# A change to a kernel

A Trainium2 kernel in raw Bass. Each change is traced through the code before it is run; then its result is given, and at the end why.

## The inputs

From the reference program:

~~~python
kernel_name = 'mk_gnn_resnorm_d4_gnn_r32_5e44c4'
~~~

The reference program's inputs, by name, type and shape:

~~~text
x: float32 [50000, 64]
src: int32 [50000]
dst: int32 [50000]
edge_attr_16: float32 [50000, 16]
edge_attr_64: float32 [50000, 64]
edge_type_3: int32 [50000]
edge_weight: float32 [50000]
node_type_2: int32 [50000]
L0_gnn_We1: float32 [192, 128]
L0_gnn_be1: float32 [128]
L0_gnn_We2: float32 [128, 64]
L0_gnn_be2: float32 [64]
L0_gnn_Wn1: float32 [192, 128]
L0_gnn_bn1: float32 [128]
L0_gnn_Wn2: float32 [128, 64]
L0_gnn_bn2: float32 [64]
L1_gnn_W: float32 [64, 64]
L1_gnn_b: float32 [64]
L2_gnn_W1: float32 [2, 64, 64]
L2_gnn_b1: float32 [2, 64]
L2_gnn_W2: float32 [2, 64, 64]
L2_gnn_b2: float32 [2, 64]
L2_gnn_W3: float32 [2, 64, 64]
L2_gnn_b3: float32 [2, 64]
L2_gnn_W4: float32 [2, 64, 64]
L2_gnn_b4: float32 [2, 64]
L2_gnn_W5: float32 [3, 16, 64]
L2_gnn_b5: float32 [3, 64]
L3_gnn_W: float32 [64, 192]
L3_gnn_b: float32 [64]
~~~

## The kernel

This version passes the check below. Parts that the changes do not touch are left out, as marked.

~~~python
from contextlib import ExitStack, contextmanager
import concourse.bass as bass
from concourse import mybir
P = 128
N = 50000
D = 64
HID = 128
F_EDGE = 16
NODE_TYPES = 2
EDGE_TYPES = 3
TILES = 4
GROUP = TILES * P
GROUPS = 2 * -(-N // (2 * GROUP))
WIDE = 8
WIDE_GROUPS = GROUPS * TILES // WIDE
# ... lines 16 to 18 left out
ROWS = GROUPS * GROUP
# ... lines 20 to 22 left out
EDGE_TILES = ROWS // P
WINDOW_TILES = WIDE + 1
WINDOW = WINDOW_TILES * P
PART_ROWS = 3 * 32
D_RECV = D + 2
# ... lines 28 to 33 left out
i32 = mybir.dt.int32
ALU = mybir.AluOpType
ACT = mybir.ActivationFunctionType
AX = mybir.AxisListType
def linker(engine, sem, it, per_step):
    made = [0]
    def link(ins):
        made[0] += 1
        ins.then_inc(sem, 1)
        engine.wait_ge(sem, it * per_step + made[0])
# ... lines 44 to 49 left out
        self.g, self.h, self.round = it * 2 + k, k % 2, it + k // 2
        self.tiles = bass.ds(self.g * WIDE, WIDE)
# ... lines 52 to 55 left out
def pipeline(engine, step, links=None):
# ... lines 57 to 68 left out
    def __init__(self, engine, sem, per_round, passed=None):
        self.engine, self.sem, self.per_round, self.passed = engine, sem, per_round, passed
        self.it, self.made, self.base = 0, 0, 0
    def link(self, ins):
        ins.then_inc(self.sem, 1)
        self.made += 1
        self.engine.wait_ge(self.sem, self.it * self.per_round + (self.base + self.made))
        if self.passed is not None:
            self.engine.sem_inc(self.passed, 1)
    def enter(self, it):
        self.it, self.base, self.made = it, self.base + self.made, 0
    def leave(self, rounds):
        assert self.made == self.per_round, self.made
        self.it, self.base, self.made = 0, self.base + rounds * self.made, 0
# ... lines 83 to 85 left out
        self.g, self.h, self.round = it * 2 + k, k % 2, it + k // 2
        self.tiles = bass.ds(self.g * WIDE, WIDE)
        self.exists = not fixed or 0 <= k < WIDE_GROUPS
    def at(self, d):
        return Turn(self.it, self.k + d, self.fixed)
def turns(engine, step, links=None, drain=2):
# ... lines 92 to 106 left out
def phase_semaphores(nc, tag, names):
    sems = {n: nc.alloc_semaphore(name=tag + n) for n in names}
    yield sems
    nc.all_engine_barrier()
    nc.clear_and_free_semaphores(list(sems.values()))
    nc.all_engine_barrier()
def over_features(columns):
    return columns.unsqueeze(2).to_broadcast([P, TILES, D])
def build(nc, io):
    with ExitStack() as whole:
        def sb(name, shape, dt=f32):
            return whole.enter_context(nc.sbuf_tensor(name, shape, dt))
# ... lines 119 to 122 left out
        def table(name, width, n=ROWS):
            return nc.dram_tensor(name, (n, width), f32).ap()
# ... lines 125 to 132 left out
        h3_t = table("h3_t", D)
# ... lines 134 to 140 left out
        def wide_group_of(tab, g, width=D):
            return tab.rearrange("(q t) d -> q t d", t=WIDE)[bass.ds(g * P, P), :, 0:width]
        x_all = sb("x_all", [P, WIDE_GROUPS * WIDE, D])
        ident = sb("ident", [P, P])
# ... lines 145 to 153 stand in the diff
        Wn1a, Wn1b, Wn2 = sb("Wn1a", [P, HID]), sb("Wn1b", [P, HID]), sb("Wn2", [HID, D])
        be1, bn1 = sb("be1", [HID, 1]), sb("bn1", [HID, 1])
        be2, bn2 = sb("be2", [P, D]), sb("bn2", [P, D])
        Wconv = sb("Wconv", [D + 1, D])
        W1234 = sb("W1234", [P, 4 * D])
        b1234_parts = sb("b1234_parts", [PART_ROWS, WIDE, 4 * D], bf16)
# ... lines 160 to 166 stand in the diff
        numbers_all = sb("numbers_all", [P, WIDE_GROUPS, 2, WINDOW_TILES])
        index_all = sb("index_all", [P, WIDE_GROUPS, 3, WINDOW_TILES], i32)
        starts = sb("starts", [1, 4 * P], i32)
        sorted_flag = sb("sorted_flag", [1, 1], i32)
        band = sb("band", [P, 3 * P], bf16)
        deg_count = sb("deg_count", [P, WIDE_GROUPS * WIDE, 2])
# ... lines 173 to 178 stand in the diff
        gath_b = [[sem(f"gath_b{h}{t}") for t in range(TILES)] for h in range(2)]
        passed = sem("passed")
        sent_done, recv_done = [sem(f"sent_done{k}") for k in range(2)], sem("recv_done")
        idx_loaded = [sem(f"idx_loaded{h}") for h in range(2)]
        loaded = [sem(f"loaded{h}") for h in range(2)]
        feat_loaded = [sem(f"feat_loaded{h}") for h in range(2)]
# ... lines 185 to 197 left out
        def clear(eng, tab, done):
            flat = fill(tab)
            part = flat.shape[1] // 6
# ... lines 201 to 204 left out
        def edge_buffers(c, tag):
# ... lines 206 to 211 left out
            feat = [eb(f"feat{h}", [P, TILES, F_EDGE]) for h in range(2)]
# ... lines 213 to 220 left out
            msg = eb("msg", [P, TILES, D_RECV])
            typed = eb("typed", [P, TILES, EDGE_TYPES * (F_EDGE + 1)])
# ... lines 223 to 227 left out
            return (idx, cat, side, extra, feat, scat_idx, rows_a, rows_b, idx_f, gidx,
                    same, masked, small, msg, typed, catT, sideT, hiddenT, work, hw)
# ... lines 230 to 240 stand in the diff
                (be2, io["be2"].unsqueeze(0).to_broadcast([P, D])),
                (bn2, io["bn2"].unsqueeze(0).to_broadcast([P, D])),
                (Wconv[0:D, :], io["W_conv"]), (Wconv[D:D + 1, :], io["b_conv"].unsqueeze(0)),
                *[(Wsign_rows[:, :, copy, :], io["W_sign"].rearrange("o (m f) -> o m f", m=3)) for copy in range(2)],
# ... lines 245 to 268 left out
            def _(pool):
# ... lines 270 to 273 left out
                pool.affine_select(out=ident[:], in_=ident[:], compare_op=ALU.not_equal, fill=1.0,
                                   base=0, pattern=[[-1, P]], channel_multiplier=1).then_inc(ready, 1)
                pool.affine_select(out=earlier[:], in_=earlier[:], compare_op=ALU.is_gt, fill=0.0,
                                   base=0, pattern=[[-1, P]], channel_multiplier=1).then_inc(ready, 1)
# ... lines 278 to 312 left out
        with ExitStack() as c:
            s = c.enter_context(phase_semaphores(nc, "fi_", (
                "loaded", "iota", "tile", "gathered", "start", "stored", "back", "link", "bad", "total", "flag")))
            COLS = 4
            STARTS = COLS * P
            def buf(name, shape, dt=f32):
                return c.enter_context(nc.sbuf_tensor("fi_" + name, shape, dt))
            firsts_i, firsts = buf("firsts_i", [P, EDGE_TILES], i32), buf("firsts", [P, EDGE_TILES])
# ... lines 321 to 404 left out
        def compare_bands(S, numbers):
            for k in range(WINDOW_TILES):
                met = [t for kk, t in MEETINGS if kk == k]
                low, high = (met[0] - k + 1) * P, (met[-1] - k + 2) * P
                ins = nc.vector.tensor_scalar(S[:, k, low:high], band[:, low:high], numbers[:, 0, k:k + 1], None, ALU.is_equal)
            return ins
        def sum_bands(S, part_of_tile, sums_of_tile):
            for t in range(WIDE):
                met = [k for k, tt in MEETINGS if tt == t]
                for k in met:
                    for part in range(3):
                        ins = nc.tensor.matmul(sums_of_tile(t), band_block(S, k, t), part_of_tile(k, part),
                                               start=(k == met[0] and part == 0), stop=(k == met[-1] and part == 2))
            return ins
        def window_columns():
            COLS = WIDE_GROUPS * WINDOW_TILES
            ROWS_OF_CHUNK = 14 * WINDOW_TILES
            CHUNKS = COLS // ROWS_OF_CHUNK
# ... lines 423 to 434 stand in the diff
                    rest = flat[CHUNKS * ROWS_OF_CHUNK * P:COLS * P].rearrange("(q p) -> q p", p=P)
                    return (tile[0:ROWS_OF_CHUNK, 0:CHUNKS, :], whole_rows), (tile[0:REST, CHUNKS, :], rest)
                def by_group(flat):
                    return flat[:, 0:COLS].rearrange("p (g k) -> p g k", k=WINDOW_TILES)
                @block.sync
                def _(sp):
# ... lines 441 to 451 stand in the diff
                        for chunk in range(CHUNKS + 1):
                            q = ROWS_OF_CHUNK if chunk < CHUNKS else REST
                            at = chunk * ROWS_OF_CHUNK
                            ins = nc.tensor.transpose(bank[n][:, at:at + q], numbers_f[0:q, n, chunk, :], ident[0:q, 0:q])
                    ins.then_inc(s["columns"], 1)
                @block.vector
# ... lines 458 to 468 stand in the diff
                    link(dve.tensor_copy(index_all[:, :, 0, :], by_group(bank[1])))
                    link(dve.tensor_scalar(negative[:], numbers_all[:, :, 1, :], 0.0, None, ALU.is_lt))
                    link(dve.tensor_scalar(index_all[:, :, 2, :], by_group(bank[0]), float(ROWS - 1), None, ALU.min))
                    dve.scalar_tensor_tensor(index_all[:, :, 1, :], by_group(bank[1]), 2.0, negative[:], ALU.mult, ALU.add).then_inc(s["done"], 1)
        class Parts:
# ... lines 474 to 476 left out
            def act_first(self, act, g, h, rows):
                nc.scalar.activation(self.parts[h][:, :, 0, :], rows, ACT.Copy).then_inc(self.first, 1)
            def dve_remainder(self, dve, g, h, rows):
                dve.wait_ge(self.first, g + 1)
                nc.vector.tensor_tensor(rows, rows, self.parts[h][:, :, 0, :], ALU.subtract).then_inc(self.remainder, 1)
# ... lines 482 to 489 left out
        def take_halves(pair, width, out):
            for half in range(2):
                sums = pair[half][:, 0:4 * width].rearrange("p (t d) -> p t d", t=4)
                ins = nc.vector.tensor_copy(out[:, half * 4:half * 4 + 4, :], sums)
            return ins
        def window_sums(tag, table_rows, sums, width, gathered_from=None, signed=False):
            gathers = gathered_from is not None
            weighed = gathers and not signed
            with ExitStack() as c:
# ... lines 499 to 501 left out
                rows_loaded = [s[f"rows_loaded{h}"] for h in range(2)]
                out_stored = [s[f"out_stored{h}"] for h in range(2)]
                def buf(name, shape, dt=f32):
                    return [c.enter_context(nc.sbuf_tensor(f"{tag}{name}{h}", shape, dt)) for h in range(2)]
                K = WINDOW_TILES
                numbers, index = buf("numbers", [P, 2, K]), buf("index", [P, K], i32)
                in_rows, S, out = buf("rows", [P, K, width]), buf("S", [P, K, 3 * P], bf16), buf("out", [P, WIDE, width])
                parts = Parts(buf("parts", [P, K, 3, width], bf16), s["first"], s["remainder"], s["second"], s["split"])
# ... lines 510 to 569 left out
                def _(dve):
# ... lines 571 to 589 left out
                    def step(b, first, last):
# ... lines 591 to 595 left out
                        dve.wait_ge(rows_loaded[b.h], (b.round + 1) * (16 * K if gathers else 16))
# ... lines 597 to 605 left out
                        parts.dve_third(dve, b.g, b.h, in_rows[b.h][:])
                        if not last:
                            bands(b.next(), first)
# ... lines 609 to 615 stand in the diff
                    "idx_f", "wide", "same", "scat_idx", "transposed", "in_T", "hidden", "hidden_T",
                    "out", "msg", "sums", "rows", "rows_free", "link", "ones_set", "msg_stored0", "msg_stored1",
                    "windows", "sp_passed")))
# ... lines 619 to 621 left out
                msg = [c.enter_context(nc.sbuf_tensor(f"{tag}messages{h}", [P, TILES, D_RECV], f32)) for h in range(2)]
                block = c.enter_context(nc.Block())
                @block.sync
                def _(sp):
                    def load(h, it):
                        sp.wait_ge(in_free[h], it + free_at)
                        sp.dma_start(idx[h][:], io["idx"][bass.ds((it * 2 + h) * P, P), :]).then_inc(idx_loaded[h], 16)
# ... lines 629 to 803 left out
            def rows(name, width=D, slots=None):
                def one(n):
                    return c.enter_context(nc.sbuf_tensor(tag + n, [P, WIDE, width], f32))
                return one(name) if slots is None else [one(f"{name}{h}") for h in range(slots)]
# ... lines 808 to 812 left out
        def wide_rows(flat, width=D):
            return flat[:, 0:WIDE * width].rearrange("p (t d) -> p t d", t=WIDE)
        class Norm:
# ... lines 816 to 819 left out
            def centre(self, link, v, centred):
                link(nc.vector.tensor_reduce(self.total[:], v, AX.X, ALU.add))
                link(nc.vector.tensor_scalar(self.mean[:], self.total[:], 1.0 / D, None, ALU.mult))
                nc.vector.tensor_tensor(self.centred[:], v, per_row(self.mean[:]), ALU.subtract).then_inc(centred, 1)
            def variance(self, dve, link, g, square, var):
                dve.wait_ge(square, g + 1)
                link(nc.vector.tensor_reduce(self.sum_sq[:], self.square[:], AX.X, ALU.add))
                nc.vector.tensor_scalar(self.var[:], self.sum_sq[:], 1.0 / D, LN_EPS, ALU.mult, ALU.add).then_inc(var, 1)
            def scale(self, dve, link, out, g, std, done):
                dve.wait_ge(std, g + 1)
                link(nc.vector.reciprocal(self.rstd[:], self.std[:]))
                nc.vector.tensor_tensor(out, self.centred[:], per_row(self.rstd[:]), ALU.mult).then_inc(done, 1)
            def act_square(self, act, g, centred, square):
                act.wait_ge(centred, g + 1)
                nc.scalar.activation(self.square[:], self.centred[:], ACT.Square).then_inc(square, 1)
            def act_root(self, act, g, var, std):
# ... lines 836 to 847 stand in the diff
                    "dis", "centred", "square", "var", "std", "link", "pool_link")))
                rows, numbers = wide_buffers(c, "n0_")
# ... lines 850 to 1134 left out
                                nc.scalar.activation(rows_b[h][:], tiled(bank[6], D), ACT.Copy).then_inc(s["rows"], 1)
# ... lines 1136 to 1141 left out
            with ExitStack() as c:
# ... lines 1143 to 1154 left out
                onehotT = c.enter_context(nc.sbuf_tensor("n1_onehotT", [PART_ROWS, P], bf16))
# ... lines 1156 to 1203 left out
                        pool.tensor_tensor(x_typed[:, :, 0:D], x2[b.h][:], x_typed[:, :, D:2 * D], ALU.subtract).then_inc(s["typed"], 1)
# ... lines 1205 to 1449 left out
                                nc.vector.tensor_tensor(small[2][:, TILES:2 * TILES], score, small[2][:, 0:TILES], ALU.subtract).then_inc(s["score"], 1)
# ... lines 1451 to 1454 left out
                                nc.vector.tensor_tensor(msg[:, :, 0:D], hw[:, :, 0:D], over_features(small[5][:, 0:TILES]), ALU.mult).then_inc(s["msg"], 1)
# ... lines 1456 to 1501 left out
                                nc.scalar.activation(rows_b[h][:], tiled(bank[6], D), ACT.Copy).then_inc(s["rows"], 1)
# ... lines 1503 to 1508 left out
            with ExitStack() as c:
# ... lines 1510 to 1518 left out
                x3T = c.enter_context(nc.sbuf_tensor("n2_x3T", [P, PAIRS * P], f32))
# ... lines 1520 to 1724 left out
        def rows_of(tab, g, width=D):
            return tab[bass.ds(g * (WIDE * P), WIDE * P), 0:width].rearrange("(t p) d -> p t d", p=P)
# ... lines 1727 to 1730 left out
        def first_node_stage():
            with ExitStack() as c:
# ... lines 1733 to 1749 left out
                Wpair = c.enter_context(nc.sbuf_tensor("f0_Wpair", [P, 2, D], f32))
# ... lines 1751 to 1965 left out
        def typed_columns():
            with ExitStack() as c:
# ... lines 1968 to 1973 left out
                top, second = [c.enter_context(nc.sbuf_tensor(f"tc_{n}", [P, D], bf16)) for n in ("top", "second")]
# ... lines 1975 to 2008 left out
                    dve.tensor_scalar(onehotT_all[:], types_i[:], odd[0:PART_ROWS, 0:1], None, ALU.is_equal).then_inc(s["done"], 1)
        class Sums:
            def __init__(self, c, tag, s, width=D):
                def buf(name, shape, dt=f32):
                    return [c.enter_context(nc.sbuf_tensor(f"{tag}{name}{h}", shape, dt)) for h in range(2)]
# ... lines 2014 to 2030 left out
            def matmuls(self, b, to):
                return sum_bands(self.S[b.h], lambda k, part: self.parts.parts[b.h][:, k, part, :],
                                 lambda t: to[:, t * D:(t + 1) * D]).then_inc(self.s["agg"], 1)
        SUM_NAMES = ("numbers", "index", "S", "first", "remainder", "second", "split", "agg", "rows_loaded0", "rows_loaded1", "link")
        def convolution():
            with ExitStack() as c:
# ... lines 2037 to 2049 left out
                onehotT = [c.enter_context(nc.sbuf_tensor(f"f1_onehotT{h}", [PART_ROWS, P], bf16)) for h in range(2)]
# ... lines 2051 to 2098 left out
                def _(pe):
# ... lines 2100 to 2119 left out
                    def transposes(b):
# ... lines 2121 to 2124 left out
                        for t in range(WIDE):
                            ins = nc.tensor.transpose(typed_psum[:, t * P:(t + 1) * P], x_typed[:, t, :], ident[:])
# ... lines 2127 to 2191 left out
                def _(dve):
# ... lines 2193 to 2210 left out
                        nc.vector.scalar_tensor_tensor(centred[:], per_group(total[:]), -1.0 / D, v[:], ALU.mult, ALU.add).then_inc(s["centred"], 1)
# ... lines 2212 to 2218 left out
                        nc.vector.tensor_tensor(x_typed[:, :, 0:D], centred[:], per_group(rstd_0[:]), ALU.mult).then_inc(s["typed"], 1)
                    def step(b):
# ... lines 2221 to 2239 left out
                        if l.exists:
                            dve.wait_ge(s["square"], l.g + 1)
                            nc.vector.tensor_reduce(sum_sq[:], square[:], AX.X, ALU.add).then_inc(s["sum_sq"], 1)
                            scale(l)
                    turns(dve, step, links)
        def attention(expand):
            with ExitStack() as c:
# ... lines 2247 to 2254 stand in the diff
                K = WINDOW_TILES
                TW = EDGE_TYPES * (F_EDGE + 1)
                GATHERS = K if expand else 2 * K
                PAIRS = WIDE // 2
# ... lines 2259 to 2276 stand in the diff
                w_psum, last_psum, h3_psum, agg_psum, x3_psum, z_psum = bank[0], bank[1], bank[2], bank[3:5], bank[5], bank[6:8]
                block = c.enter_context(nc.Block())
                @block.sync
# ... lines 2280 to 2298 stand in the diff
                            sp.wait_ge(s["z_out"], b.g * PAIRS + half * 2 + 2)
                            sp.dma_start(rows_of(z3_t, b.g, 2 * D)[:, tiles, :], z_out[:, tiles, :]).then_inc(z_stored[half], 16)
                            sp.dma_start(own_rows(own3_t, b.g)[:, tiles, :], f_out[:, tiles, :]).then_inc(z_stored[half], 16)
# ... lines 2302 to 2316 left out
                def _(pool):
                    pool.iota(type_id_i[:], [[0, 1]], base=0, channel_multiplier=1).then_inc(s["type_ids"], 1)
                    def step(b):
# ... lines 2320 to 2325 left out
                        for k in range(K):
# ... lines 2327 to 2329 left out
                            if not expand:
                                pool.indirect_dma_start(h3_rows[b.h][:, k, :], None, h3_t,
                                                        bass.IndirectOffsetOnAxis(ap=dst_index[b.h][:, k:k + 1], axis=0)
                                                        ).then_inc(rows_loaded[b.h], 16)
# ... lines 2334 to 2337 left out
                def _(pe):
                    def features(b):
                        if b.at(-1).exists:
                            pe.wait_ge(s["hw"], b.g)
                        pe.wait_ge(s["typed"], b.g + 1)
# ... lines 2343 to 2349 stand in the diff
                            pe.wait_ge(s["product"], b.g)
                        pe.wait_ge(s["h3_split"], b.g + 1)
                        pe.wait_ge(s["across"], b.g + 1)
                        pe.sem_inc(pe_passed, 1)
                        for k in range(K):
                            to = h3_psum[:, k * D:(k + 1) * D] if k < WIDE else last_psum[:, D:2 * D]
# ... lines 2356 to 2362 stand in the diff
                        pe.wait_ge(s["x3_T"], b.g + 1)
                        for j in range(PAIRS):
                            if b.at(-1).exists or j >= 2:
                                pe.wait_ge(s["z_out"], b.g * PAIRS + j - 1)
                            pe.sem_inc(pe_passed, 1)
                            nc.tensor.matmul(z_psum[j % 2][:, 0:6 * D], x3T[:, j * P:(j + 1) * P],
                                             Wsign[:].rearrange("p t d -> p (t d)"), start=True, stop=False)
                            nc.tensor.matmul(z_psum[j % 2][:, 0:6 * D], ones_parts[:], b_sign_parts[:], start=False, stop=True).then_inc(s["z"], 1)
                    def add_up(b):
                        if b.at(-2).exists:
                            pe.wait_ge(s["centred"], b.g - 1)
                        pe.wait_ge(s["split"], b.g + 1)
                        pe.wait_ge(s["S"], b.g + 1)
                        pe.sem_inc(pe_passed, 1)
                        sums.matmuls(b, agg_psum[b.h])
                    def transposes(b):
                        if b.at(-1).exists:
                            pe.wait_ge(s["x3_T"], b.g)
                        pe.wait_ge(s["x3"], b.g + 1)
                        pe.sem_inc(pe_passed, 1)
                        for j in range(PAIRS):
                            ins = nc.tensor.transpose(x3_psum[:, j * P:(j + 1) * P], x3[:, 2 * j:2 * j + 2, :].rearrange("p t d -> p (t d)"), ident[:])
                        ins.then_inc(s["x3_psum"], 1)
# ... lines 2386 to 2402 left out
                def _(act):
                    act.preload_act_table_set("natural_log_exp_and_others")
                    def pair_copied(b, j):
                        if j % 2 == 0 and b.at(-1).exists:
                            act.wait_ge(z_stored[j // 2], b.g * 32)
# ... lines 2408 to 2410 left out
                        nc.scalar.activation(f_out[:, 2 * j:2 * j + 2, :], out[:, :, 2 * D:3 * D], ACT.Copy).then_inc(s["z_out"], 1)
                    def first(b):
                        if b.at(-2).exists:
                            act.wait_ge(s["agg"], b.g - 1)
# ... lines 2415 to 2427 stand in the diff
                            own_first(b)
                            own_second(b)
                        if expand and n.exists:
                            own_first(n)
                        if b.exists:
                            act.wait_ge(s["score"], b.g + 1)
# ... lines 2434 to 2465 left out
                def _(dve):
# ... lines 2467 to 2477 left out
                    def take_index(b):
                        if not expand:
                            nc.vector.tensor_scalar(dst_index[b.h][:], index_all[:, bass.ds(b.g, 1), 2, :].rearrange("p g k -> p (g k)"),
# ... lines 2481 to 2503 stand in the diff
                        h24 = h24_rows[b.h]
                        both = h24[:, 0:WIDE, :].rearrange("p t (a d) -> p t a d", a=2)
                        nc.vector.tensor_tensor(both, both, wide_rows(w_psum).unsqueeze(2).to_broadcast([P, WIDE, 2, D]), ALU.add)
                        both = h24[:, WIDE, :].rearrange("p (a d) -> p a d", a=2)
                        nc.vector.tensor_tensor(both, both, last_psum[:, 0:D].unsqueeze(1).to_broadcast([P, 2, D]), ALU.add).then_inc(s["hw"], 1)
# ... lines 2509 to 2520 stand in the diff
                    def messages(b):
                        dve.wait_ge(s["exp"], b.g + 1)
                        link(nc.vector.tensor_reduce(exp_total[:], exped[:].unsqueeze(2), AX.X, ALU.add))
                        link(nc.vector.reciprocal(quotient[:], exp_total[:]))
                        link(nc.vector.tensor_tensor(weight[:], exped[:], quotient[:], ALU.mult))
                        nc.vector.tensor_tensor(msg[:], h24_rows[b.h][:, :, 0:D], weight[:].unsqueeze(2).to_broadcast([P, K, D]), ALU.mult).then_inc(s["msg"], 1)
                    def step(b):
# ... lines 2528 to 2537 left out
                        if b.exists:
# ... lines 2539 to 2541 left out
                            if n.exists:
                                by_type(n)
                                if expand:
                                    own_remainder(n)
                                    compare_across(n)
                                    own_third(n)
                        if l.exists:
                            dve.wait_ge(s["agg"], l.g + 1)
                            link(nc.vector.tensor_tensor(v[:], wide_rows(agg_psum[l.h]), x_all[:, l.tiles, :], ALU.add))
                            link(nc.vector.tensor_reduce(total[:], v[:], AX.X, ALU.add))
                            nc.vector.scalar_tensor_tensor(centred[:], per_group(total[:]), -1.0 / D, v[:], ALU.mult, ALU.add).then_inc(s["centred"], 1)
                        if b.exists:
                            messages(b)
                        if b.exists and n.exists:
                            sums.bands(dve, n)
                        if l.exists:
                            dve.wait_ge(s["square"], l.g + 1)
                            nc.vector.tensor_reduce(sum_sq[:], square[:], AX.X, ALU.add).then_inc(s["sum_sq"], 1)
                        if b.exists:
                            sums.parts.dve_remainder(dve, b.g, b.h, msg[:])
                        if l.exists:
                            dve.wait_ge(s["rstd"], l.g + 1)
                            if l.at(-1).exists:
                                dve.wait_ge(s["kept"], l.g)
                                dve.wait_ge(s["x3_psum"], l.g)
                            nc.vector.tensor_tensor(x3[:], centred[:], per_group(rstd[:]), ALU.mult).then_inc(s["x3"], 1)
# ... lines 2568 to 2570 left out
        def signed_means():
            with ExitStack() as c:
# ... lines 2573 to 2575 left out
                rows_loaded, own_loaded, y_stored = [[s[f"{n}{h}"] for h in range(2)] for n in ("rows_loaded", "own_loaded", "y_stored")]
                rows, numbers = wide_buffers(c, "f3_")
                K = WINDOW_TILES
# ... lines 2579 to 2581 left out
                o, o_square, v, centred, square = [rows(n) for n in ("o", "o_square", "v", "centred", "square")]
                o_sum_sq, o_log, o_scale, total, sum_sq, log, rstd = numbers("o_sum_sq", "o_log", "o_scale", "total", "sum_sq", "log", "rstd")
                agg_psum = bank[0:2]
# ... lines 2585 to 2657 left out
                def _(dve):
                    links = Links(dve, s["link"], 2 * 5)
                    link = links.link
                    def step(b):
# ... lines 2662 to 2687 left out
                            nc.vector.scalar_tensor_tensor(centred[:], per_group(total[:]), -1.0 / D, v[:], ALU.mult, ALU.add).then_inc(s["centred"], 1)
                        if b.exists and b.at(1).exists:
                            sums.bands(dve, b.at(1))
                        if l.exists:
                            dve.wait_ge(s["square"], l.g + 1)
                            nc.vector.tensor_reduce(sum_sq[:], square[:], AX.X, ALU.add).then_inc(s["sum_sq"], 1)
                            dve.wait_ge(s["rstd"], l.g + 1)
                            if l.at(-2).exists:
                                dve.wait_ge(y_stored[l.h], l.round * 16)
                            nc.vector.tensor_tensor(y[l.h][:], centred[:], per_group(rstd[:]), ALU.mult).then_inc(s["y"], 1)
                    turns(dve, step, links, drain=1)
        def fast():
            edge_messages("m0_", in_order=True)
            window_columns()
            window_sums("w0_", messages_t, recv_sum, D_RECV)
# ... lines 2703 to 2709 stand in the diff
            fast()
            nc.all_engine_barrier()
        with nc.Else():
# ... lines 2713 to 2715 left out
def kernel(x, src, dst, edge_attr_16, edge_attr_64, edge_type_3, edge_weight, node_type_2, **weights):
# ... lines 2717 to 2722 left out
    def columns(a, tiles=TILES):
        return np.ascontiguousarray(padded(a).reshape(-1, P, tiles).transpose(1, 0, 2).reshape(P, GROUPS * TILES))
    def in_order(a, pads):
# ... lines 2726 to 2747 left out
    arrays, io = {}, {}
    for name, a in named.items():
        a = np.ascontiguousarray(a)
        arrays["in_" + name] = a
        io[name] = nc.dram_tensor("in_" + name, a.shape, mybir.dt.from_np(a.dtype), kind="ExternalInput").ap()
    io["out"] = nc.dram_tensor("out", (ROWS, D), f32, kind="ExternalOutput").ap()
# ... lines 2754 to 2756 left out
~~~

## The check

Each version is built for the chip and then run in the instruction-level simulator with its race detector on. The run must end, and the outputs must be finite and agree with the reference within bounds. A version can fail by a data race, a semaphore race, a deadlock, NaN or inf, wrong values, a read of memory that it has not written, or a refusal by the build. The simulator fills memory that was never written with NaN and refuses most reads of bytes that still belong to an earlier tile.

## Change 1, to the kernel above

~~~diff
--- before.py
+++ after.py
@@ -145,9 +145,6 @@
         earlier = sb("earlier", [P, P])
         dump_row_i, dump_row = sb("dump_row_i", [P, 1], i32), sb("dump_row", [P, 1])
         ew_all = sb("ew_all", [P, GROUPS * TILES])
-        etype_all = sb("etype_all", [P, GROUPS * TILES], i32)
-        ntype_all = sb("ntype_all", [P, GROUPS * TILES], i32)
-        recv_all = sb("recv_all", [P, GROUPS * TILES], i32)
         dis_all = sb("dis_all", [P, GROUPS * TILES])
         rcount_all = sb("rcount_all", [P, GROUPS * TILES])
         We1a, We1b, We2 = sb("We1a", [P, HID]), sb("We1b", [D, HID]), sb("We2", [HID, D])
@@ -160,7 +157,6 @@
         W5 = sb("W5", [EDGE_TYPES * (F_EDGE + 1), 2, D])
         Wsign = sb("Wsign", [P, 2, 3 * D])
         b_sign = sb("b_sign", [P, D])
-        Wsign_rows = sb("Wsign_rows", [D, 3, 2, D])
         starts_t = nc.dram_tensor("starts_t", (4 * P,), i32).ap()
         windows_dst, windows_src = [nc.dram_tensor(f"windows_{n}", (WIDE_GROUPS * WINDOW,), i32).ap() for n in ("dst", "src")]
         windows_ew = nc.dram_tensor("windows_ew", (WIDE_GROUPS * WINDOW,), f32).ap()
@@ -173,6 +169,8 @@
         ntype_all_f = sb("ntype_all_f", [P, WIDE_GROUPS * WIDE])
         ones_parts, b_sign_parts = sb("ones_parts", [PART_ROWS, P], bf16), sb("b_sign_parts", [PART_ROWS, 6 * D], bf16)
         ln_eps = sb("ln_eps", [P, 1])
+        node_number = sb("node_number", [P, 3])
+        dst_rows_t = nc.dram_tensor("dst_rows_t", (WIDE_GROUPS, WINDOW), bf16).ap()
         wide_bank = [ps(f"bank{2 * n}_{2 * n + 1}", [P, 2 * GROUP]) for n in range(4)]
         bank = [wide_bank[n // 2][:, n % 2 * GROUP:(n % 2 + 1) * GROUP] for n in range(8)]
         gath_a = [[sem(f"gath_a{h}{t}") for t in range(TILES)] for h in range(2)]
@@ -230,11 +228,12 @@
         with ExitStack() as c:
             zeroed, wsign_ready, wsign_t, biases, bias_link = c.enter_context(phase_semaphores(
                 nc, "setup_", ("zeroed", "wsign_ready", "wsign_t", "biases", "bias_link"))).values()
+            Wsign_rows = c.enter_context(nc.sbuf_tensor("setup_Wsign_rows", [D, 3, 2, D], f32))
             b1234, rest, top = [c.enter_context(nc.sbuf_tensor(f"setup_{n}", [PART_ROWS, WIDE, 4 * D], dt))
                                 for n, dt in (("b1234", f32), ("rest", f32), ("top", bf16))]
             block = c.enter_context(nc.Block())
             loads = [
-                (ew_all, io["ew_cols"]), (etype_all, io["etype_cols"]), (ntype_all, io["ntype_cols"]),
+                (ew_all, io["ew_cols"]),
                 (We1a, io["We1"][0:P]), (We1b, io["We1"][P:P + D]), (We2, io["We2"]),
                 (Wn1a, io["Wn1"][0:P]), (Wn1b[0:D, :], io["Wn1"][D:2 * D]), (Wn1b[D:2 * D, :], io["Wn1"][P:P + D]), (Wn2, io["Wn2"]),
                 (be1, io["be1"].unsqueeze(1)), (bn1, io["bn1"].unsqueeze(1)),
@@ -423,12 +422,14 @@
             REST = COLS - CHUNKS * ROWS_OF_CHUNK
             assert 0 < REST < ROWS_OF_CHUNK <= P and COLS <= GROUP
             with ExitStack() as c:
-                s = c.enter_context(phase_semaphores(nc, "wc_", ("loaded", "iota", "floats", "columns", "link", "done")))
+                s = c.enter_context(phase_semaphores(nc, "wc_", ("loaded", "iota", "floats", "first", "firsts", "columns", "relative", "rows_stored", "link", "done")))
                 numbers_i = c.enter_context(nc.sbuf_tensor("wc_numbers_i", [P, 2, CHUNKS + 1, P], i32))
                 numbers_f = c.enter_context(nc.sbuf_tensor("wc_numbers_f", [P, 3, CHUNKS + 1, P], f32))
                 first_i = c.enter_context(nc.sbuf_tensor("wc_first_i", [P, WIDE_GROUPS, WINDOW_TILES], i32))
                 first = c.enter_context(nc.sbuf_tensor("wc_first", [P, WIDE_GROUPS, WINDOW_TILES], f32))
                 negative = c.enter_context(nc.sbuf_tensor("wc_negative", [P, WIDE_GROUPS, WINDOW_TILES], f32))
+                relative = c.enter_context(nc.sbuf_tensor("wc_relative", [P, CHUNKS + 1, P], bf16))
+                number_i = c.enter_context(nc.sbuf_tensor("wc_number_i", [P, 3], i32))
                 block = c.enter_context(nc.Block())
                 def parts(flat, tile):
                     whole_rows = flat[0:CHUNKS * ROWS_OF_CHUNK * P].rearrange("(c q p) -> q c p", q=ROWS_OF_CHUNK, p=P)
@@ -441,11 +442,22 @@
                     for flat, tile in ((windows_dst, numbers_i[:, 0]), (windows_src, numbers_i[:, 1]), (windows_ew, numbers_f[:, 2])):
                         for to, source in parts(flat, tile):
                             sp.dma_start(to, source).then_inc(s["loaded"], 16)
+                    sp.wait_ge(s["relative"], 2)
+                    for tile_rows, to in parts(dst_rows_t.rearrange("g n -> (g n)"), relative):
+                        sp.dma_start(to, tile_rows).then_inc(s["rows_stored"], 16)
+                    sp.wait_ge(s["rows_stored"], 32)
                 @block.gpsimd
                 def _(pool):
                     pool.iota(first_i[:], [[WIDE * P, WIDE_GROUPS], [P, WINDOW_TILES]], base=0, channel_multiplier=0).then_inc(s["iota"], 1)
+                    pool.iota(number_i[:], [[P, 3]], base=-P, channel_multiplier=1).then_inc(s["iota"], 1)
                 @block.tensor
                 def _(pe):
+                    pe.wait_ge(s["first"], 1)
+                    for chunk in range(CHUNKS + 1):
+                        q = ROWS_OF_CHUNK if chunk < CHUNKS else REST
+                        at = chunk * ROWS_OF_CHUNK
+                        ins = nc.tensor.transpose(bank[3][0:q, chunk * P:(chunk + 1) * P], first[:].rearrange("p g k -> p (g k)")[:, at:at + q], ident[:])
+                    ins.then_inc(s["firsts"], 1)
                     pe.wait_ge(s["loaded"], 96)
                     pe.wait_ge(s["floats"], 2)
                     for n in range(3):
@@ -458,11 +470,20 @@
                 def _(dve):
                     links = Links(dve, s["link"], 0)
                     link = links.link
-                    dve.wait_ge(s["iota"], 1)
-                    link(dve.tensor_copy(first[:], first_i[:]))
+                    dve.wait_ge(s["iota"], 2)
+                    dve.tensor_copy(first[:], first_i[:]).then_inc(s["first"], 1)
+                    dve.wait_ge(s["first"], 1)
+                    link(dve.tensor_copy(node_number[:], number_i[:]))
                     dve.wait_ge(s["loaded"], 96)
                     dve.tensor_copy(numbers_f[0:ROWS_OF_CHUNK, 0:2, 0:CHUNKS, :], numbers_i[0:ROWS_OF_CHUNK, :, 0:CHUNKS, :]).then_inc(s["floats"], 1)
                     dve.tensor_copy(numbers_f[0:REST, 0:2, CHUNKS, :], numbers_i[0:REST, :, CHUNKS, :]).then_inc(s["floats"], 1)
+                    dve.wait_ge(s["firsts"], 1)
+                    dve.wait_ge(s["floats"], 2)
+                    base = bank[3][:, 0:(CHUNKS + 1) * P].rearrange("q (c p) -> q c p", p=P)
+                    dve.tensor_tensor(relative[0:ROWS_OF_CHUNK, 0:CHUNKS, :], numbers_f[0:ROWS_OF_CHUNK, 0, 0:CHUNKS, :],
+                                      base[0:ROWS_OF_CHUNK, 0:CHUNKS, :], ALU.subtract).then_inc(s["relative"], 1)
+                    dve.tensor_tensor(relative[0:REST, CHUNKS, :], numbers_f[0:REST, 0, CHUNKS, :],
+                                      base[0:REST, CHUNKS, :], ALU.subtract).then_inc(s["relative"], 1)
                     dve.wait_ge(s["columns"], 1)
                     link(dve.tensor_tensor(numbers_all[:, :, 0, :], by_group(bank[0]), first[:], ALU.subtract))
                     link(dve.tensor_copy(numbers_all[:, :, 1, :], by_group(bank[2])))
@@ -609,7 +630,7 @@
                         if last:
                             take_sums(b)
                     pipeline(dve, step)
-        def edge_messages(tag, in_order):
+        def edge_messages(tag, in_order, recv_all=None):
             indices = TILES if in_order else 2 * TILES
             with ExitStack() as c:
                 s = c.enter_context(phase_semaphores(nc, tag, (
@@ -836,12 +857,18 @@
                 act.wait_ge(var, g + 1)
                 nc.scalar.activation(self.std[:], self.var[:], ACT.Sqrt).then_inc(std, 1)
         def general():
+          with ExitStack() as only:
+            columns_loaded = only.enter_context(nc.semaphore("columns_loaded"))
+            etype_all, ntype_all, recv_all = [only.enter_context(nc.sbuf_tensor(n, [P, GROUPS * TILES], i32)) for n in ("etype_all", "ntype_all", "recv_all")]
+            nc.sync.dma_start(etype_all[:], io["etype_cols"]).then_inc(columns_loaded, 16)
+            nc.sync.dma_start(ntype_all[:], io["ntype_cols"]).then_inc(columns_loaded, 16)
+            nc.sync.wait_ge(columns_loaded, 32)
             gathers_a = gathers_b = STEPS * 16
             adds = 0
             idx_at = STEPS * 16
             free_at = STEPS
             loaded_at, stored_at = [STEPS * 16] * 2, [0, 0]
-            edge_messages("e0_", in_order=False)
+            edge_messages("e0_", in_order=False, recv_all=recv_all)
             with ExitStack() as c:
                 s = c.enter_context(phase_semaphores(nc, "n0_", (
                     "transposed", "in_T", "hidden", "hidden_T", "out", "x1", "y1", "biased", "deg", "root_deg",
@@ -2247,8 +2274,8 @@
                 s = c.enter_context(phase_semaphores(nc, "f2_", SUM_NAMES + (
                     "typed", "w", "score", "exp", "hw", "product", "msg", "type_ids", "once", "centred", "square", "sum_sq", "log", "rstd", "x3", "kept",
                     "x3_psum", "x3_T", "z", "z_out", "feat_loaded", "z_stored0", "z_stored1", "sp_passed",
-                    "nodes_loaded0", "nodes_loaded1", "across", "h3_first", "h3_remainder", "h3_second", "h3_split", "h3_rows")))
-                rows_loaded, nodes_loaded, z_stored = [[s[f"{n}{h}"] for h in range(2)] for n in ("rows_loaded", "nodes_loaded", "z_stored")]
+                    "nodes_loaded", "across", "h3_first", "h3_remainder", "h3_second", "h3_split", "h3_rows")))
+                rows_loaded, z_stored = [[s[f"{n}{h}"] for h in range(2)] for n in ("rows_loaded", "z_stored")]
                 rows, numbers = wide_buffers(c, "f2_")
                 def buf(name, shape, dt=f32):
                     return c.enter_context(nc.sbuf_tensor(f"f2_{name}", shape, dt))
@@ -2259,18 +2286,18 @@
                 sums = Sums(c, "f2_", s)
                 h24_rows = [buf(f"h24_rows{h}", [P, K, 2 * D]) for h in range(2)]
                 if expand:
-                    across = [buf(f"across{h}", [P, 3, WINDOW], bf16) for h in range(2)]
-                    dst_row = [buf(f"dst_row{h}", [P, WINDOW], bf16) for h in range(2)]
-                    h3_own = [buf(f"h3_own{h}", [P, WIDE, D]) for h in range(2)]
-                    h3_parts = [buf(f"h3_parts{h}", [P, WIDE, 3, D], bf16) for h in range(2)]
+                    across, dst_row = buf("across", [P, 3, WINDOW], bf16), buf("dst_row", [P, WINDOW], bf16)
+                    h3_own, h3_parts = buf("h3_own", [P, WIDE, D]), buf("h3_parts", [P, WIDE, 3, D], bf16)
                 else:
                     h3_rows = [buf(f"h3_rows{h}", [P, K, D]) for h in range(2)]
                     dst_index = [buf(f"dst_index{h}", [P, K], i32) for h in range(2)]
-                feat, types, typedT = buf("feat", [TW, WINDOW]), buf("types", [TW, WINDOW], i32), buf("typedT", [TW, WINDOW])
+                feat, types = buf("feat", [TW, WINDOW]), buf("types", [TW, WINDOW], i32)
                 type_id_i, type_id, type_step = buf("type_id_i", [TW, 1], i32), buf("type_id", [TW, 1]), buf("type_step", [TW, 5])
-                product, msg = buf("product", [P, K, D]), buf("msg", [P, K, D])
+                msg = buf("msg", [P, K, D])
+                product_of = msg
                 score, top, below, exped, exp_total, quotient, weight = [buf(f"number{n}", [P, K]) for n in range(7)]
-                v, centred, square, x3 = rows("v"), rows("centred"), rows("square"), rows("x3_")
+                v, centred, x3 = rows("v"), rows("centred"), rows("x3_")
+                square = v
                 total, sum_sq, log, rstd = numbers("total", "sum_sq", "log", "rstd")
                 x3T = buf("x3T", [P, PAIRS * P])
                 z_out, f_out = rows("z_out", 2 * D), rows("f_out")
@@ -2280,19 +2307,19 @@
                 def _(sp):
                     def load(b):
                         if b.at(-1).exists:
-                            sp.wait_ge(s["typed"], b.g)
+                            sp.wait_ge(s["w"], b.g)
                         sp.sem_inc(s["sp_passed"], 1)
                         start = sp.value_load(starts[0:1, bass.ds(b.g * WIDE, 1)], min_val=0, max_val=ROWS)
                         window = bass.ds(start, WINDOW)
                         sp.dma_start(feat[:], io["edge16_T"][:, window]).then_inc(s["feat_loaded"], 16)
                         sp.dma_start(types[:], io["etype_lin"].unsqueeze(0)[:, window].to_broadcast([TW, WINDOW])).then_inc(s["feat_loaded"], 16)
                     def load_nodes(b):
-                        if b.at(-2).exists:
-                            sp.wait_ge(s["h3_split"], b.g - 1)
-                            sp.wait_ge(s["across"], b.g - 1)
+                        if b.at(-1).exists:
+                            sp.wait_ge(s["h3_split"], b.g)
+                            sp.wait_ge(s["across"], b.g)
                             sp.sem_inc(s["sp_passed"], 1)
-                        sp.dma_start(h3_own[b.h][:], rows_of(h3_t, b.g)).then_inc(nodes_loaded[b.h], 16)
-                        sp.dma_start(dst_row[b.h][:], dst_rows_t[bass.ds(b.g, 1), :].to_broadcast([P, WINDOW])).then_inc(nodes_loaded[b.h], 16)
+                        sp.dma_start(h3_own[:], rows_of(h3_t, b.g)).then_inc(s["nodes_loaded"], 16)
+                        sp.dma_start(dst_row[:], dst_rows_t[bass.ds(b.g, 1), :].to_broadcast([P, WINDOW])).then_inc(s["nodes_loaded"], 16)
                     def store(b):
                         for half in range(2):
                             tiles = slice(half * 4, half * 4 + 4)
@@ -2343,7 +2370,7 @@
                         pe.sem_inc(pe_passed, 1)
                         for k in range(K):
                             to = w_psum[:, k * D:(k + 1) * D] if k < WIDE else last_psum[:, 0:D]
-                            ins = nc.tensor.matmul(to, typedT[:, k * P:(k + 1) * P], W5[:, 0, :], start=True, stop=True)
+                            ins = nc.tensor.matmul(to, feat[:, k * P:(k + 1) * P], W5[:, 0, :], start=True, stop=True)
                         ins.then_inc(s["w"], 1)
                     def own_to_edges(b):
                         if b.at(-1).exists:
@@ -2356,7 +2383,7 @@
                             met = [t for kk, t in MEETINGS if kk == k]
                             for t in met:
                                 for part in range(3):
-                                    ins = nc.tensor.matmul(to, across[b.h][:, t - k + 1, k * P:(k + 1) * P], h3_parts[b.h][:, t, part, :],
+                                    ins = nc.tensor.matmul(to, across[:, t - k + 1, k * P:(k + 1) * P], h3_parts[:, t, part, :],
                                                            start=(t == met[0] and part == 0), stop=(t == met[-1] and part == 2))
                         ins.then_inc(s["h3_rows"], 1)
                     def product(b):
@@ -2415,13 +2442,13 @@
                         act.wait_ge(s["msg"], b.g + 1)
                         sums.parts.act_first(act, b.g, b.h, msg[:])
                     def own_first(b):
-                        if b.at(-2).exists:
-                            act.wait_ge(s["h3_rows"], b.g - 1)
-                        act.wait_ge(nodes_loaded[b.h], (b.round + 1) * 32)
-                        nc.scalar.activation(h3_parts[b.h][:, :, 0, :], h3_own[b.h][:], ACT.Copy).then_inc(s["h3_first"], 1)
+                        if b.at(-1).exists:
+                            act.wait_ge(s["h3_rows"], b.g)
+                        act.wait_ge(s["nodes_loaded"], (b.g + 1) * 32)
+                        nc.scalar.activation(h3_parts[:, :, 0, :], h3_own[:], ACT.Copy).then_inc(s["h3_first"], 1)
                     def own_second(b):
                         act.wait_ge(s["h3_remainder"], b.g + 1)
-                        nc.scalar.activation(h3_parts[b.h][:, :, 1, :], h3_own[b.h][:], ACT.Copy).then_inc(s["h3_second"], 1)
+                        nc.scalar.activation(h3_parts[:, :, 1, :], h3_own[:], ACT.Copy).then_inc(s["h3_second"], 1)
                     def step(b):
                         l, ll, n = b.at(-1), b.at(-2), b.at(1)
                         if expand and b.k == 0 and b.fixed:
@@ -2481,23 +2508,21 @@
                                                     1.0, None, ALU.mult)
                         sums.take_index(b, 0, None)
                     def by_type(b):
+                        dve.wait_ge(s["feat_loaded"], (b.g + 1) * 32)
+                        nc.vector.scalar_tensor_tensor(feat[:], types[:], type_id[:, 0:1], feat[:], ALU.is_equal, ALU.mult).then_inc(s["typed"], 1)
+                    def compare_across(b):
                         if b.at(-1).exists:
-                            dve.wait_ge(s["w"], b.g)
-                        dve.wait_ge(s["feat_loaded"], (b.g + 1) * 32)
-                        nc.vector.scalar_tensor_tensor(typedT[:], types[:], type_id[:, 0:1], feat[:], ALU.is_equal, ALU.mult).then_inc(s["typed"], 1)
-                    def compare_across(b):
-                        if b.at(-2).exists:
-                            dve.wait_ge(s["h3_rows"], b.g - 1)
-                        dve.wait_ge(nodes_loaded[b.h], (b.round + 1) * 32)
+                            dve.wait_ge(s["h3_rows"], b.g)
+                        dve.wait_ge(s["nodes_loaded"], (b.g + 1) * 32)
                         for diagonal in range(3):
-                            ins = nc.vector.tensor_scalar(across[b.h][:, diagonal, :], dst_row[b.h][:], node_number[:, diagonal:diagonal + 1], None, ALU.is_equal)
+                            ins = nc.vector.tensor_scalar(across[:, diagonal, :], dst_row[:], node_number[:, diagonal:diagonal + 1], None, ALU.is_equal)
                         ins.then_inc(s["across"], 1)
                     def own_remainder(b):
                         dve.wait_ge(s["h3_first"], b.g + 1)
-                        nc.vector.tensor_tensor(h3_own[b.h][:], h3_own[b.h][:], h3_parts[b.h][:, :, 0, :], ALU.subtract).then_inc(s["h3_remainder"], 1)
+                        nc.vector.tensor_tensor(h3_own[:], h3_own[:], h3_parts[:, :, 0, :], ALU.subtract).then_inc(s["h3_remainder"], 1)
                     def own_third(b):
                         dve.wait_ge(s["h3_second"], b.g + 1)
-                        nc.vector.tensor_tensor(h3_parts[b.h][:, :, 2, :], h3_own[b.h][:], h3_parts[b.h][:, :, 1, :], ALU.subtract).then_inc(s["h3_split"], 1)
+                        nc.vector.tensor_tensor(h3_parts[:, :, 2, :], h3_own[:], h3_parts[:, :, 1, :], ALU.subtract).then_inc(s["h3_split"], 1)
                     def scores(b):
                         dve.wait_ge(rows_loaded[b.h], (b.round + 1) * 16 * GATHERS)
                         dve.wait_ge(s["w"], b.g + 1)
@@ -2509,12 +2534,12 @@
                         dve.wait_ge(s["hw"], b.g + 1)
                         if expand:
                             dve.wait_ge(s["h3_rows"], b.g + 1)
-                            nc.vector.tensor_tensor(product[:, 0:WIDE, :], h24[:, 0:WIDE, D:2 * D], wide_rows(h3_psum), ALU.mult)
-                            nc.vector.tensor_tensor(product[:, WIDE, :], h24[:, WIDE, D:2 * D], last_psum[:, D:2 * D], ALU.mult).then_inc(s["product"], 1)
+                            nc.vector.tensor_tensor(product_of[:, 0:WIDE, :], h24[:, 0:WIDE, D:2 * D], wide_rows(h3_psum), ALU.mult)
+                            nc.vector.tensor_tensor(product_of[:, WIDE, :], h24[:, WIDE, D:2 * D], last_psum[:, D:2 * D], ALU.mult).then_inc(s["product"], 1)
                         else:
-                            nc.vector.tensor_tensor(product[:], h24[:, :, D:2 * D], h3_rows[b.h][:], ALU.mult).then_inc(s["product"], 1)
+                            nc.vector.tensor_tensor(product_of[:], h24[:, :, D:2 * D], h3_rows[b.h][:], ALU.mult).then_inc(s["product"], 1)
                         dve.wait_ge(s["product"], b.g + 1)
-                        link(nc.vector.tensor_reduce(score[:], product[:], AX.X, ALU.add))
+                        link(nc.vector.tensor_reduce(score[:], product_of[:], AX.X, ALU.add))
                         link(nc.vector.tensor_scalar(weight[:], score[:], HEAD_DIM ** -0.5, None, ALU.mult))
                         link(nc.vector.tensor_reduce(top[:], weight[:].unsqueeze(2), AX.X, ALU.max))
                         nc.vector.tensor_tensor(below[:], weight[:], top[:], ALU.subtract).then_inc(s["score"], 1)
@@ -2703,7 +2728,7 @@
             typed_columns()
             first_node_stage()
             convolution()
-            attention(expand=False)
+            attention(expand=True)
             signed_means()
         with nc.If(is_sorted == 1):
             nc.all_engine_barrier()
~~~

### Trace

1. The diff, hunk by hunk.
 - Globals: `etype_all`, `ntype_all`, `recv_all` and `Wsign_rows` leave the whole-kernel space. `node_number` [P,3] and DRAM `dst_rows_t` [49,1152] bf16 arrive.
 - Setup: `Wsign_rows` becomes local, and two loads are dropped.
 - `window_columns`: new semaphores, `relative`, `number_i`, transposes into `bank[3]`, and a store to `dst_rows_t`.
 - `edge_messages` takes `recv_all`. `general` allocates and loads its columns.
 - `attention`: single `across`, `dst_row`, `h3_own`, `h3_parts` and one `nodes_loaded`; `feat` is masked in place; `product_of = msg`; `square = v`.
 - `fast` calls `attention(expand=True)`.

2. Space. GROUPS = 98, so WIDE_GROUPS = 49, K = 9, WINDOW = 1152. The globals lose 3·1568 + 1536 = 6240 B and gain 12. Attention loses `h3_rows` 4608, `dst_index` 72, `product` 2304, `typedT` 4608 and `square` 2048, or 13640. It gains `across` 6912, `dst_row` 2304, `h3_own` 2048 and `h3_parts` 3072, or 14336. The net is about 5.5 KB less than in the passing version. Setup and `general` only move what they held before. `window_columns` adds 1024 + 12 B, below what the globals gave back.

3. Shapes in `window_columns`. COLS = 441, ROWS_OF_CHUNK = 126, CHUNKS = 3, REST = 63. Each transpose takes [128,q] with `ident[:]` and writes `bank[3][0:q, chunk*P:(chunk+1)*P]`; chunk 3 ends at column 512, exactly the bank. Both subtracts have one PSUM input and one SBUF input, with bf16 output in SBUF. That fits the rule in the Trainium skill's PSUM page of at most one PSUM tensor for VectorE.

4. Order there. Iota gives 2 and DVE waits 2. `first` goes to 1 before PE reads it. `firsts` follows the last of four transposes, which complete in program order. `floats` reaches 2 before `numbers_f` is read. `relative` reaches 2 before SP stores, and the two stores give 32, which SP waits for. Could PE write the bank DVE reads? After `firsts`, PE writes banks 0 to 2 only. `Links(..., 0)` multiplies by zero, and the link moved from `first` to `node_number` leaves the count as it was.

5. Values. `node_number[p,j]` = p + 128(j−1). `relative` = dst − 1024g − 128k. Block `t - k + 1` therefore matches dst − 1024g = p + 128t, the row of `h3_own[:, t]`. Does bf16 spoil it? The compared numbers are −128 to 255, all exact; integers beyond 256 round to 256 or more and cannot fall on them. A neighbouring group's edges find no t among `met`, and the sum bands skip them too.

6. `feat` in place. `by_type(0)` waits `feat_loaded` 32 and raises `typed`; PE waits 1, reads, raises `w`. `load(1)` waits `w` ≥ 1, covering PE's read of `feat` and, through `typed`, DVE's read of `types`. At g = 24 the load waits 24; at g = 48 it waits 48. The DVE instruction reads and writes identical positions.

7. One `nodes_loaded`. Load 0 gives 32. Load 1 waits `h3_split` ≥ 1 and `across` ≥ 1, so ACT's two copies and DVE's reads of `h3_own` and `dst_row` are over, and every wait for 32 was met. The next target is 64 and the last 1568. No later increment can fill an earlier count.

8. `across` and `h3_parts`. `own_first(1)` and `compare_across(1)` wait `h3_rows` ≥ 1, raised by PE's last read for group 0. `own_third` follows through `h3_second`. Cycle? `own_to_edges(0)` needs only `h3_split` and `across` of its own group, so ACT's `own_first(1)` can be reached. The order of PE's step and the place of `own_second(n)` are left out.

9. `product_of = msg`. In a group, `link(nc.vector.tensor_reduce(score[:], product_of[:]...` is waited for before `messages` writes `msg`. Across groups, `scores(b+1)` must follow ACT's second read and the DVE third of b. `dve_remainder` stands near the step's end; the third is on unprinted lines. `add_up` for b needs `split`, and three unprinted lines after `x3` leave room for it, but that order is not shown.

10. `square = v`. The `centred` increment comes with the last read of `v`, and ACT writes only after it. DVE waits `square`, reduces, then waits `rstd`, which ACT makes from `sum_sq`, before the next step writes `v`.

11. Bank 1, now doubly used. `last_psum[:, 0:D]` takes `w` for k = 8 and `last_psum[:, D:2 * D]` takes the h3 row for k = 8. DVE reads the first half after only `rows_loaded` and `w`. Can `own_to_edges(b)` write the second half then? It waits `product` ≥ b, `h3_split` and `across` ≥ b+1, none of which is `hw(b)`. If PE issues `features(b)` first, that pair is unordered on one bank and quadrant, which the PSUM page calls a collision even at disjoint columns. If `own_to_edges(b)` comes first, `w` covers it because matmuls complete in program order. The call order is left out.

12. The reverse pair in bank 1: `features(n)` waits `typed(n)`, which DVE raises in `by_type(n)`; if `scores(b)` stands before it, as the unprinted lines 2539-2541 suggest, the product read of `D:2 * D` is over. The start flags of one group run after the previous group in that bank is complete, so clearing bits harms nothing.

13. `general`. SP alone waits `columns_loaded` 32; the phase that follows ends in an all-engine barrier before the node stage. `edge_messages` gets the local `recv_all`. In the fast path the default is None with `in_order=True`; whether it is touched there is on unprinted lines. The names `node_number` and `dst_rows_t` are written in `window_columns`, ahead of attention.

14. Weighing. Space falls, values come out right and single-buffer reuse closes by `w`, `h3_rows`, `h3_split` and `across`. The riskiest new access is DVE's read of `last_psum[:, 0:D]` beside PE's h3 matmul in bank 1. It closes through `dve.wait_ge(s["w"], b.g + 1)` only if PE issues the h3 group first. No printed line proves a fault, so a pass is forecast, with a bank conflict as the main alternative.

Verdict before the run: it passes the check (chance of passing: 62 in 100).

### Result

The version failed with a data race.

~~~text
PsumBankConflict: PSUM bank conflict (core 0): DVE READ(bank0_1) and the earlier PE WRITE(bank0_1) both use PSUM bank 1, partitions 0-31, and nothing orders them: the earlier instruction is PE instruction #11956 and engine DVE is only synchronized with PE instructions through #11887.
Prior Instruction I-5817 :  PE Matmult out=[dt.float32@bank0_1_set+576:[[1024, 128], [1, 64]]] in=[dt.bfloat16@f2_h3_parts_set+1472:[[1536, 128], [1, 64]], dt.bfloat16@f2_across_set+1024:[[3456, 128], [1, 128]]] start_tensor_calc=False stop_tensor_calc=True tile_size=(128, 128) tile_position=(0, 0)  update:S[f2_h3_rows]++1
Current Instruction I-7407 : DVE TensorTensor out=[dt.float32@f2_h24_rows0_set+1024:[[1152, 128], [1, 128]]] in=[dt.float32@f2_h24_rows0_set+1024:[[1152, 128], [1, 128]], dt.float32@bank0_1_set+512:[[1024, 128], [0, 2], [1, 64]]] op=AluOpType.add  update:S[f2_hw]++1
~~~

## Trying a fix

Step 11 found this fault and left it open on call order. `bank0_1_set+576` is its `last_psum[:, D:2 * D]`, `+512` its `last_psum[:, 0:D]`. The `MEETINGS` pairs number 23, times three parts 69, and #11956 - #11887 = 69: `features(b)` comes first, so `w` cannot cover `own_to_edges(b)`. The `h3_rows` wait must precede both `hw` adds.

~~~diff
--- before.py
+++ after.py
@@ -2527,4 +2527,6 @@
                         dve.wait_ge(rows_loaded[b.h], (b.round + 1) * 16 * GATHERS)
                         dve.wait_ge(s["w"], b.g + 1)
+                        if expand:
+                            dve.wait_ge(s["h3_rows"], b.g + 1)
                         h24 = h24_rows[b.h]
                         both = h24[:, 0:WIDE, :].rearrange("p t (a d) -> p t a d", a=2)
@@ -2534,5 +2536,4 @@
                         dve.wait_ge(s["hw"], b.g + 1)
                         if expand:
-                            dve.wait_ge(s["h3_rows"], b.g + 1)
                             nc.vector.tensor_tensor(product_of[:, 0:WIDE, :], h24[:, 0:WIDE, D:2 * D], wide_rows(h3_psum), ALU.mult)
                             nc.vector.tensor_tensor(product_of[:, WIDE, :], h24[:, WIDE, D:2 * D], last_psum[:, D:2 * D], ALU.mult).then_inc(s["product"], 1)
~~~

DVE now reads bank 1 only after the last h3 matmul of its group. No cycle arises: `own_to_edges(b)` needs the previous `product` and its own `h3_split` and `across`, and the failing run had it written before `hw(b)`. Counts and space stay unchanged. The main risk is a later fault hidden until now, such as the reuse of `msg` as `product_of` against the split of the previous group, whose order rests on left-out lines. Chance of passing: 82 in 100.

The patched version passed the check.

The pass confirms that waiting for `h3_rows` earlier orders the pair, with no cycle or hidden fault reported; it was not run on a chip. This cures the fault. "must precede both `hw` adds" is false: the first reads `w_psum`, bank 0. Between the adds the wait would do; as placed, it gives up the first add's overlap with the h3 matmuls. The count 23 rests on the left-out `MEETINGS`.

## Why change 1 failed

The rule agrees with the Trainium skill's PSUM page: two engines may not touch one bank and quadrant together, even at different columns.

In the starting kernel `attention(expand=False)` waited for gathered `h3_rows` and multiplied from SBUF. PE then wrote no h3 result into `last_psum`, so the wait on `w` was enough.

A chip would be exposed too (not run): the page measured TensorE write against VectorE read at disjoint columns raising `PSUM_COLLISION`, with wrong data mostly read. Harm there needs actual overlap in time.

The trace in hindsight. Step 11 reached the exact pair, but step 14 kept it only as the main alternative to a pass: "No printed line proves a fault, so a pass is forecast".

Printed code pointed to the order w, then h3. DVE's step calls `by_type(n)`, which raises `typed`, before `own_remainder(n)`, `compare_across(n)` and `own_third(n)`, which lead up to the counts that h3 needs. `scores` in the failing version likewise waited for `w` and added before it executed `dve.wait_ge(s["h3_rows"], b.g + 1)`.

Step 12 let the reverse pair, `features(n)` against the product read of `D:2 * D`, rest on a reading of unprinted lines. The patched version keeps both halves in bank 1 and its run reported no conflict there, which agrees with that reading, though the place of `scores(b)` is still not printed.

The byte sums of step 2 hold: 13640 against 14336, and about 5.5 KB less overall.

To carry over. When a change switches on a path that puts a second matmul result into spare columns of a bank already in use, check that each reader of either half is ordered against the matmuls of both: it waits for them, or they wait for it. A wait for the earlier matmul group does not cover the later one.
